# A change to a kernel

A Trainium2 kernel in raw Bass for eight cores. Each change is traced through the code before it is run; then its result is given, and at the end why.

## The inputs

From the reference program:

~~~python
kernel_name = 'mk_seq_postln_d1_jaxref_1024_d3841e'
def setup_inputs(seed: int = 0):
    np.random.seed(seed)
    _w = jnp.asarray
    def _L0_attn_setup():
        import jax, jax.numpy as jnp
        import numpy as np
        import math
        B, T, C = (2, 2048, 1024)
        H = 16
        D = C // H
        def alibi_slopes(n_heads):
            start = 2.0 ** (-2.0 ** (-(math.log2(n_heads) - 3)))
            return jnp.asarray([start * start ** i for i in range(n_heads)], dtype=jnp.float32)
        key = jax.random.key(seed)
        ks = jax.random.split(key, 6)
        x = jax.random.normal(ks[0], (B, T, C), dtype=jnp.float32)
        W_attn = jax.random.normal(ks[1], (C, 3 * C), dtype=jnp.float32) * 0.02
        b_attn = jnp.zeros((3 * C,), dtype=jnp.float32)
        W_proj = jax.random.normal(ks[2], (C, C), dtype=jnp.float32) * 0.02
        b_proj = jnp.zeros((C,), dtype=jnp.float32)
        temperature = jnp.ones((1,), dtype=jnp.float32) * 2.0
        return {'x': x, 'W_attn': W_attn, 'b_attn': b_attn, 'W_proj': W_proj, 'b_proj': b_proj, 'temperature': temperature}
    _L0_attn_in = _L0_attn_setup()
    def _L0_ffn_setup():
        import jax, jax.numpy as jnp
        import numpy as np
        D_IN, D_HID = (1024, 4096)
        def _ternary(key, shape):
            return jax.random.randint(key, shape, -1, 2).astype(jnp.float32)
        def _tlin(x, w, s):
            return jnp.einsum('bsi,oi->bso', x, w) * s
        key = jax.random.key(seed)
        ks = jax.random.split(key, 12)
        inv = lambda fan: 1.0 / np.sqrt(fan).astype(np.float32)
        return {'x': jax.random.normal(ks[0], (4, 2048, D_IN), dtype=jnp.float32), 'w1_w': _ternary(ks[1], (D_HID, D_IN)), 'w1_s': jax.random.uniform(ks[2], (D_HID,), dtype=jnp.float32) * inv(D_IN), 'w2_w': _ternary(ks[3], (D_HID, D_IN)), 'w2_s': jax.random.uniform(ks[4], (D_HID,), dtype=jnp.float32) * inv(D_IN), 'h1_w': _ternary(ks[5], (D_HID, D_HID)), 'h1_s': jax.random.uniform(ks[6], (D_HID,), dtype=jnp.float32) * inv(D_HID), 'h2_w': _ternary(ks[7], (D_HID, D_HID)), 'h2_s': jax.random.uniform(ks[8], (D_HID,), dtype=jnp.float32) * inv(D_HID), 'w3_w': _ternary(ks[9], (D_IN, D_HID)), 'w3_s': jax.random.uniform(ks[10], (D_IN,), dtype=jnp.float32) * inv(D_HID)}
    _L0_ffn_in = _L0_ffn_setup()
    _d = {
        "L0_attn_x": _L0_attn_in["x"],
        "L0_attn_W_attn": _L0_attn_in["W_attn"],
        "L0_attn_b_attn": _L0_attn_in["b_attn"],
        "L0_attn_W_proj": _L0_attn_in["W_proj"],
        "L0_attn_b_proj": _L0_attn_in["b_proj"],
        "L0_attn_temperature": _L0_attn_in["temperature"],
        "L0_ffn_w1_w": _L0_ffn_in["w1_w"],
        "L0_ffn_w1_s": _L0_ffn_in["w1_s"],
        "L0_ffn_w2_w": _L0_ffn_in["w2_w"],
        "L0_ffn_w2_s": _L0_ffn_in["w2_s"],
        "L0_ffn_h1_w": _L0_ffn_in["h1_w"],
        "L0_ffn_h1_s": _L0_ffn_in["h1_s"],
        "L0_ffn_h2_w": _L0_ffn_in["h2_w"],
        "L0_ffn_h2_s": _L0_ffn_in["h2_s"],
        "L0_ffn_w3_w": _L0_ffn_in["w3_w"],
        "L0_ffn_w3_s": _L0_ffn_in["w3_s"],
    }
    _x0 = _d["L0_attn_x"]
    _d["L0_attn_x"] = jax.random.normal(jax.random.fold_in(jax.random.key(seed), 1), (4, 4096, 1024), dtype=_x0.dtype)
    del _x0
    return _d
~~~

## The kernel

This version passes the check below. Parts that the changes do not touch are left out, as marked.

~~~python
import math
import contextlib
import numpy as np
import ml_dtypes
import concourse.bass as bass
import concourse.mybir as mybir
from concourse.bass_utils import run_bass_kernel_spmd
F32 = mybir.dt.float32
BF16 = mybir.dt.bfloat16
AX = mybir.AxisListType
ALU = mybir.AluOpType
ACT = mybir.ActivationFunctionType
bf16 = ml_dtypes.bfloat16
B, T, C, H, D, HID = 4, 4096, 1024, 16, 64, 4096
NT = 2048
SUBS = ([0, 3, 4, 7, 8, 11, 12, 15], [1, 2, 5, 6, 9, 10, 13, 14])
NEG = -1.0e20
NSLOT = 4
NPT = 3
NST = 8
# ... lines 21 to 23 left out
P2 = []
for _J in range(4):
    P2 += [(_J, kt, 2, 0, 512) for kt in range(0, 8 * _J + 4, 2)]
    P2 += [(_J, 8 * _J + 4, 4, 256, 256)]
NR = len(P2)
assert len(P1) == 2 * NR
P2_END = [sum(p[0] <= J for p in P2) for J in range(4)]
# ... lines 31 to 36 stand in the diff
    WSLOTS += [("h", _p, k) for k in range(128)]
    WSLOTS += [("w3", _p, k) for k in range(16)]
WIDX = {w: n for n, w in enumerate(WSLOTS)}
WVAL, _tot = [], [0] * NW
for _n, _w in enumerate(WSLOTS):
    _tot[_n % NW] += 32 if _w[0] == "w12" else 16
    WVAL.append(_tot[_n % NW])
class Local:
    def __init__(self, sem):
        self.sem, self.n = sem, 0
    def inc(self, ins):
        self.n += 1
        ins.then_inc(self.sem, 1)
        return self.n
def _build():
    nc = bass.Bass("TRN2", target_bir_lowering=False)
    def inp(name, shape, dtype=F32):
        return nc.dram_tensor(name, list(shape), dtype, kind="ExternalInput")
    def scratch(name, shape, dtype):
        return nc.dram_tensor(name, list(shape), dtype, kind="Internal")
    xT_p = inp("xT_p", [C, T])
    x_own = inp("x_own", [NT, C])
    W_attn = inp("W_attn", [C, 3 * C])
# ... lines 60 to 66 left out
    h2T = inp("h2T", [HID, HID])
    w3T = inp("w3T", [HID, C])
    w3s = inp("w3s", [C])
    scales_in = inp("scales_in", [128, 4, 32])
    bqk_in = inp("bqk_in", [128, 2, 8])
# ... lines 72 to 79 stand in the diff
    x2_scr = scratch("x2_scr", [NT, C], F32)
    vec_scr = scratch("vec_scr", [17, NT], F32)
    rec_scr = scratch("rec_scr", [16, NT], F32)
    ctx = contextlib.ExitStack()
    stage = contextlib.ExitStack()
    def sbP(name, shape, dtype):
        return ctx.enter_context(nc.sbuf_tensor(name, list(shape), dtype))
    def sb(name, shape, dtype):
        return stage.enter_context(nc.sbuf_tensor(name, list(shape), dtype))
    id_bf = sbP("id_bf", [128, 128], BF16)
    tri1_sb = sbP("tri1_sb", [128, 128], BF16)
    tri2_sb = sbP("tri2_sb", [128, 128], BF16)
# ... lines 92 to 94 left out
    bk_sb = sbP("bk_sb", [128, 8], F32)
# ... lines 96 to 98 left out
    bproj_bc = sbP("bproj_bc", [128, C], F32)
    psum = ctx.enter_context(nc.psum_tensor("ps", [128, 4096], F32))
    psum_bf = psum.bitcast(BF16)
    def bank(i, p0=0, p1=128, off=0, n=512):
        return psum[p0:p1, 512 * i + off:512 * i + off + n]
    low = contextlib.ExitStack()
    x_fm = low.enter_context(nc.sbuf_tensor("x_fm", [128, 8, T], BF16))
    low.close()
    low = contextlib.ExitStack()
    y_all = low.enter_context(nc.sbuf_tensor("y_all", [128, 8, NT], BF16))
    Wp_sb = low.enter_context(nc.sbuf_tensor("Wp_sb", [128, 8, C], BF16))
# ... lines 110 to 112 left out
    x2bf = [low.enter_context(nc.sbuf_tensor(f"x2bf{i}", [128, C], BF16)) for i in range(4)]
# ... lines 114 to 117 left out
    V_all = sb("V_all", [128, 32, H, 65], BF16)
    wqk = contextlib.ExitStack()
    Wk_sb = wqk.enter_context(nc.sbuf_tensor("Wk_sb", [128, 8, C], BF16))
    Wq_sb = wqk.enter_context(nc.sbuf_tensor("Wq_sb", [128, 8, C], BF16))
    Wv_sb = wqk.enter_context(nc.sbuf_tensor("Wv_sb", [128, 8, C], BF16))
    bv_bc = wqk.enter_context(nc.sbuf_tensor("bv_bc", [128, C], F32))
    stag = [wqk.enter_context(nc.sbuf_tensor(f"stag{i}", [128, 512], BF16)) for i in range(NST)]
# ... lines 125 to 132 stand in the diff
    Mpart = sb("Mpart", [128, 2, 16, 8], F32)
    Mcols_bf = sb("Mcols_bf", [128, 16], BF16)
    Mt_sb = sb("Mt_sb", [16, 128], BF16)
    rsum = sb("rsum", [128, 16], F32)
    rrec = sb("rrec", [128, 16], F32)
# ... lines 138 to 141 left out
    a_buf = sb("a_buf", [128, 32, 1024], BF16)
    wring = [sb(f"wring{i}", [128, 2048], BF16) for i in range(NW)]
    w3s_bc = sb("w3s_bc", [128, C], F32)
    silu_t = sb("silu_t", [128, 1024], F32)
    lnst = sb("lnst", [128, 10, 16], F32)
    lnst2 = sb("lnst2", [128, 48], F32)
    outb = [sb(f"outb{i}", [128, C], F32) for i in range(2)]
    stage.close()
    a_f32 = a_buf.bitcast(F32)
# ... lines 151 to 160 stand in the diff
    def resid(q, half=None):
        return b_f32[:, 16 + 2 * q:18 + 2 * q, :] if half is None else b_f32[:, 16 + 2 * q + half, :]
    es = contextlib.ExitStack()
# ... lines 164 to 170 stand in the diff
    s_slot = [sem(f"slot{i}") for i in range(NSLOT)]
    s_p1, s_red, s_mbf, s_mini, s_mdma = sem("p1"), sem("red"), sem("mbf"), sem("mini"), sem("mdma")
# ... lines 173 to 179 stand in the diff
    s_w3s = sem("w3s")
    s_w = [sem(f"w{i}") for i in range(NW)]
    s_g1, s_g2, s_silu, s_glu = sem("g1"), sem("g2"), sem("silu"), sem("glu")
    s_h0, s_h1, s_gelu = sem("h0"), sem("h1"), sem("gelu")
    s_w3m, s_w3q, s_w3e, s_dloc = sem("w3m"), sem("w3q"), sem("w3e"), sem("dloc")
    s_res, s_zadd, s_sq = sem("res"), sem("zadd"), sem("sq")
    s_var2, s_sqrt2, s_fin, s_ob = sem("var2"), sem("sqrt2"), sem("fin"), sem("ob")
    s_out = [sem("out0"), sem("out1")]
# ... lines 188 to 193 left out
    def a_gpsimd(e):
        def x_block(j):
            e.dma_start(out=x_fm[:, :, 512 * j:512 * j + 512],
                        in_=xT_p[:, 512 * j:512 * j + 512].rearrange("(c q) m -> q c m", q=128)).then_inc(s_x[j], 16)
# ... lines 198 to 206 stand in the diff
        for j in range(2, 8):
            x_block(j)
        e.dma_start(out=Wv_sb[:], in_=W_attn[:, 2 * C:3 * C].rearrange("(c q) m -> q c m", q=128)).then_inc(s_wv, 16)
        e.dma_start(out=bproj_bc[:], in_=b_proj[None, :].broadcast_to([128, C])).then_inc(s_bp, 16)
        e.memset(V_all[:, :, :, 64:65], 1.0).then_inc(s_mini, 1)
    def a_sync(e):
# ... lines 213 to 215 left out
        e.dma_start(out=bk_sb[:], in_=bqk_in[:, 1, :]).then_inc(s_small, 16)
        e.dma_start(out=id_bf[:], in_=ident[:]).then_inc(s_small, 16)
        e.dma_start(out=tri1_sb[:], in_=tri1[:]).then_inc(s_small, 16)
        e.dma_start(out=tri2_sb[:], in_=tri2[:]).then_inc(s_small, 16)
# ... lines 220 to 223 left out
        e.dma_start(out=bv_bc[:], in_=b_attn[None, 2 * C:3 * C].broadcast_to([128, C])).then_inc(s_bv, 16)
        for g, (kind, oc, j) in enumerate(GROUPS):
            e.wait_ge(s_aev, g + 1)
            scr, col = (K_scr, 512 * j) if kind == "K" else (Q_scr, 512 * (j // 2))
# ... lines 228 to 248 stand in the diff
        e.wait_ge(s_wv, 16)
        for jt in range(32):
            for nh in range(2):
                n = 2 * jt + nh
                if n >= 4:
                    e.wait_ge(s_vev, n - 3)
                for c in range(8):
                    mm = e.matmul(bank(4 + n % 4), x_fm[:, c, 128 * jt:128 * jt + 128],
                                  Wv_sb[:, c, 512 * nh:512 * nh + 512], start=(c == 0), stop=(c == 7))
                mm.then_inc(s_vmm, 1)
    def a_scalar(e):
        e.wait_ge(s_small, 112)
        for g, (kind, oc, j) in enumerate(GROUPS):
            if g >= NST:
                e.wait_ge(s_st[g % NST], 16 * (g // NST))
            if kind == "Q" and g == 16:
# ... lines 265 to 271 stand in the diff
        e.wait_ge(s_small, 112)
        e.tensor_scalar_mul(tstat[0:1, 1:2], tstat[0:1, 0:1], 8.0).then_inc(s_pro, 1)
        e.wait_ge(s_pro, 1)
        e.reciprocal(tstat[0:1, 2:3], tstat[0:1, 1:2]).then_inc(s_pro, 1)
# ... lines 276 to 283 left out
        for jt in range(32):
            for nh in range(2):
                n = 2 * jt + nh
                e.wait_ge(s_vmm, n + 1)
                e.tensor_tensor(V_all[:, jt, 8 * nh:8 * nh + 8, 0:64], bank(4 + n % 4).rearrange("p (h c) -> p h c", c=64),
                                bv_bc[:, 512 * nh:512 * nh + 512].rearrange("p (h c) -> p h c", c=64), ALU.add).then_inc(s_vev, 1)
# ... lines 290 to 293 left out
    RING = []
    RING_AT = {}
    for _g in range(ROUNDS):
        _h, _r = divmod(_g, NR)
        items = [("max", _h - 1)] if _r == 1 and 1 <= _h <= H else []
        if _h < H:
            items += [("tile", _h, 2 * _r), ("tile", _h, 2 * _r + 1)]
# ... lines 301 to 315 stand in the diff
        load_head(1)
        e.wait_ge(s_vev, 64)
        load_head(2)
        load_head(3)
        for h in range(H):
            e.wait_ge(s_red, RING_NO[("max", h)] + 1)
            e.dma_start(out=Qh[h % NSLOT][64:65, :], in_=Mt_sb[:]).then_inc(s_slot[h % NSLOT], 16)
            if 1 <= h and h + 3 < H:
                load_head(h + 3)
    def b_tensor(e):
        def ring(n):
            what, h = RING[n][0], RING[n][1]
            i = h % NSLOT
            if n >= 2:
                e.wait_ge(s_red, n - 1)
            if what == "max":
                e.wait_ge(s_mbf, h + 1)
                mm = e.transpose(psum_bf[0:16, 1024 * (n % 2):1024 * (n % 2) + 128], Mcols_bf[:], id_bf[:])
            else:
                j, kt = P1[RING[n][2]]
# ... lines 336 to 345 stand in the diff
            i = h % NSLOT
            J, kt0, nt, q0, nq = P2[n]
            if n == 0:
                e.wait_ge(s_slot[i], slot_ready(h))
            if u >= 2:
                e.wait_ge(s_exp, u - 1)
# ... lines 352 to 363 stand in the diff
            J, kt0, nt, q0, nq = P2[n]
            m = 4 * h + J
            e.wait_ge(s_exp, u + 1)
            if kt0 == 0 and m >= 2:
# ... lines 368 to 375 stand in the diff
        for g in range(ROUNDS):
            u = g - NR - LAG
            its = RING_AT[g]
# ... lines 379 to 388 left out
    def b_vector(e):
        def recip(h):
# ... lines 391 to 394 left out
            e.reciprocal(rrec[:], rsum[:]).then_inc(s_rec, 1)
        e.memset(Mpart[:], 2.0 * NEG).then_inc(s_mini, 1)
        e.wait_ge(s_mini, 2)
        for g in range(ROUNDS):
            for n in RING_AT[g]:
                e.wait_ge(s_p1, n + 1)
                h = RING[n][1]
                if RING[n][0] == "max":
                    if h >= 1:
                        e.wait_ge(s_slot[(h - 1) % NSLOT], slot_ready(h - 1))
# ... lines 405 to 411 stand in the diff
            h, r = divmod(g, NR)
            if r == 12 and 2 <= h <= 16:
                recip(h - 2)
        recip(15)
    def b_scalar(e):
        def y_copy(m):
            h, J = divmod(m, 4)
            e.wait_ge(s_pv, NR * h + P2_END[J])
            if J == 0 and h >= 2:
                e.wait_ge(s_nrm, h - 1)
            e.copy(yst[h % 2][:, 512 * J:512 * J + 512], bank(6 + m % 2, p1=65)).then_inc(s_yev, 1)
        ends = {NR * h + P2_END[J] - 1: 4 * h + J for h in range(H) for J in range(4)}
        for u in range(NU + PVLAG):
            if u < NU:
                e.wait_ge(s_p2, u + 1)
# ... lines 427 to 433 stand in the diff
        e.wait_ge(s_vmm, 64)
        e.dma_start(out=Wp_sb[:], in_=W_proj.rearrange("(c q) m -> q c m", q=128)).then_inc(s_wp, 16)
        for h in range(H):
# ... lines 437 to 443 left out
            if h >= 1:
                e.wait_ge(s_nrm, h)
            e.dma_start(out=R_bc[:], in_=rec_scr[h:h + 1, :].broadcast_to([64, NT])).then_inc(s_rb, 16)
            e.wait_ge(s_rb, 32 * h + 32)
            if h % 2 == 0:
                e.tensor_tensor(y_all[0:64, h // 2, :], yst[h % 2][0:64, :], R_bc[:], ALU.mult).then_inc(s_nrm, 1)
            else:
                if h >= 3:
                    e.wait_ge(s_yodd, 16 * (h // 2))
                e.tensor_tensor(yodd[:], yst[h % 2][0:64, :], R_bc[:], ALU.mult).then_inc(s_nrm, 1)
                e.wait_ge(s_nrm, h + 1)
                e.dma_start(out=y_all[64:128, h // 2, :], in_=yodd[:]).then_inc(s_yodd, 16)
# ... lines 456 to 488 stand in the diff
        if k >= 2:
            e.wait_ge(s_fm, k - 1)
# ... lines 491 to 493 left out
        for c in range(8):
            mm = e.transpose(psum_bf[0:128, 1024 * b + 128 * c:1024 * b + 128 * (c + 1)], x2bf[k % 4][:, 128 * c:128 * c + 128], id_bf[:])
        mm.then_inc(s_tr, 1)
    def c_tensor(e):
        def proj(tt, ocs):
            for nh in range(2):
# ... lines 500 to 502 left out
                for oc in ocs:
                    mm = e.matmul(bank(b), y_all[:, oc, 128 * tt:128 * tt + 128], Wp_sb[:, oc, 512 * nh:512 * nh + 512],
# ... lines 505 to 511 left out
        for tt in range(3):
# ... lines 513 to 515 left out
        for tt in range(3):
            proj(tt, [7])
        for tt in range(3, 16):
# ... lines 519 to 525 left out
    def c_scalar(e):
        def square(tt):
            e.wait_ge(s_z, 2 * tt + 2)
            if tt >= 1:
                e.wait_ge(s_csq, tt)
            e.activation(silu_bf[:, 0:1024].rearrange("p (a b) -> p a b", a=2), z(tt), ACT.Square,
                         accum_out=lnst[:, 2, tt:tt + 1]).then_inc(s_csq, 1)
        def root(b):
            e.wait_ge(s_var, b + 1)
            e.activation(lnst[:, 7, 2 * b:2 * b + 2], lnst[:, 6, 2 * b:2 * b + 2], ACT.Sqrt).then_inc(s_sqrt, 1)
# ... lines 536 to 540 left out
        for tt in range(16):
# ... lines 542 to 553 left out
    def c_vector(e):
        loc = Local(s_cloc)
        L = lnst
        def var(b):
            t = slice(2 * b, 2 * b + 2)
            e.wait_ge(s_csq, 2 * b + 2)
            e.wait_ge(s_z, 4 * b + 4)
            loc.inc(e.tensor_tensor(L[:, 3, t], L[:, 0, t], L[:, 1, t], ALU.add))
            e.wait_ge(loc.sem, loc.n)
            loc.inc(e.tensor_scalar_mul(L[:, 2:4, t], L[:, 2:4, t], 1.0 / C))
            e.wait_ge(loc.sem, loc.n)
            loc.inc(e.tensor_tensor(L[:, 4, t], L[:, 3, t], L[:, 3, t], ALU.mult))
            e.wait_ge(loc.sem, loc.n)
            loc.inc(e.tensor_tensor(L[:, 4, t], L[:, 2, t], L[:, 4, t], ALU.subtract))
            e.wait_ge(loc.sem, loc.n)
            loc.inc(e.tensor_scalar_add(L[:, 5, t], L[:, 4, t], 1e-5))
            e.wait_ge(loc.sem, loc.n)
            e.reciprocal(L[:, 6, t], L[:, 5, t]).then_inc(s_var, 1)
        def rsigma(b):
            t = slice(2 * b, 2 * b + 2)
            e.wait_ge(s_sqrt, b + 1)
            loc.inc(e.tensor_tensor(L[:, 8, t], L[:, 7, t], L[:, 7, t], ALU.mult))
            e.wait_ge(loc.sem, loc.n)
            loc.inc(e.tensor_tensor(L[:, 8, t], L[:, 8, t], L[:, 5, t], ALU.mult))
            e.wait_ge(loc.sem, loc.n)
            loc.inc(e.tensor_scalar(L[:, 8, t], L[:, 8, t], -0.5, 1.5, ALU.mult, ALU.add))
            e.wait_ge(loc.sem, loc.n)
            loc.inc(e.tensor_tensor(L[:, 9, t], L[:, 7, t], L[:, 8, t], ALU.mult))
            e.wait_ge(loc.sem, loc.n)
        def normed(k):
# ... lines 584 to 595 stand in the diff
            if tt % 2 == 1 and tt >= 3:
                rsigma(tt // 2 - 1)
                normed(tt - 3)
                normed(tt - 2)
        var(7)
# ... lines 601 to 612 left out
    def w_load(e, n):
# ... lines 614 to 621 left out
        elif kind == "h":
            hT, o, half = (h1T, h2T)[k // 64], (k % 64) // 2, k % 2
            e.dma_start(out=w.rearrange("q (c m) -> q c m", m=128),
                        in_=hT[2048 * half:2048 * half + 2048, 128 * o:128 * o + 128]
                        .rearrange("(c q) m -> q c m", q=128)).then_inc(s_w[n % NW], 16)
        else:
            nh, c4 = k // 8, k % 8
            e.dma_start(out=w.rearrange("q (c m) -> q c m", m=512),
                        in_=w3T[512 * c4:512 * c4 + 512, 512 * nh:512 * nh + 512]
                        .rearrange("(c q) m -> q c m", q=128)).then_inc(s_w[n % NW], 16)
    def d_gpsimd(e):
        for n in range(NW, len(WSLOTS)):
            w_load(e, n)
    def d_sync(e):
        e.dma_start(out=w3s_bc[:], in_=w3s[None, :].broadcast_to([128, C])).then_inc(s_w3s, 16)
        for p in range(2):
            e.wait_ge(s_h1, 128 * p + 128)
            if p == 0:
                for i in range(4):
                    e.wait_ge(s_x2w[i], 64)
            for q in range(8):
                n = 8 * p + q
                e.dma_start(out=resid(q), in_=x2_scr[128 * n:128 * n + 128, :].rearrange("p (a b) -> p a b", a=2)).then_inc(s_res, 16)
# ... lines 645 to 651 stand in the diff
        for p in range(2):
            e.wait_ge(s_fm, 8 * p + 8)
            for o in range(32):
                sl = WIDX[("w12", p, o)]
                e.wait_ge(s_w[sl % NW], WVAL[sl])
                w = wring[sl % NW]
                for ts in range(2):
# ... lines 659 to 665 left out
                    for c in range(8):
                        mm = e.matmul(bank(ts), w[:, 128 * c:128 * c + 128],
# ... lines 668 to 676 left out
                    for c in range(8):
                        mm = e.matmul(bank(2 + ts), w[:, 1024 + 128 * c:1024 + 128 * c + 128],
# ... lines 679 to 683 left out
            for k in range(128):
                li, o, half = k // 64, (k % 64) // 2, k % 2
                src = (a_buf, b_buf)[li]
                sl = WIDX[("h", p, k)]
                e.wait_ge(s_w[sl % NW], WVAL[sl])
                w = wring[sl % NW]
                for ts in range(2):
# ... lines 691 to 699 left out
                    for c in range(16):
# ... lines 701 to 706 left out
                        mm = e.matmul(bank(bk), w[:, 128 * c:128 * c + 128], src[:, kk, 512 * ts:512 * ts + 512],
                                      start=(kk == 0), stop=(kk == 31))
                    if ts == 1:
# ... lines 710 to 716 stand in the diff
                w = wring[sl % NW]
                for cc in range(4):
                    c = 4 * c4 + cc
                    if nh == 0:
                        e.wait_ge(s_gelu, 128 * p + 64 + 2 * c + 2)
                    for q in range(8):
# ... lines 723 to 731 left out
                        mm = e.matmul(bank(q), a_buf[:, c, 128 * q:128 * q + 128], w[:, 512 * cc:512 * cc + 512],
                                      start=(c == 0), stop=(c == 31))
                        if c == 31:
# ... lines 735 to 740 stand in the diff
            if 8 * p + q >= 1:
                e.wait_ge(s_sq, 8 * p + q)
            e.activation(bproj_bf[:, 0:1024].rearrange("p (a b) -> p a b", a=2), zrow(q), ACT.Square,
                         accum_out=lnst2[:, 8 + q:9 + q]).then_inc(s_sq, 1)
# ... lines 745 to 750 stand in the diff
                    n = 64 * p + 2 * o + ts
                    m = 2 * o + ts
                    e.wait_ge(s_g1, n + 1)
                    if n >= 2:
                        e.wait_ge(s_glu, n - 1)
                    e.activation(silu_t[:, 512 * ts:512 * ts + 512], bank(ts), ACT.Silu, scale=scales[:, 0, o:o + 1]).then_inc(s_silu, 1)
# ... lines 757 to 762 left out
            for li, dst in enumerate((b_buf, a_buf)):
                for o in range(32):
                    for ts in range(2):
                        if ts == 0:
                            e.wait_ge(s_h0, 64 * p + 32 * li + o + 1)
                        else:
                            e.wait_ge(s_h1, 128 * p + 64 * li + 2 * o + 2)
                        if p == 1 and li == 0 and o == 0 and ts == 0:
# ... lines 771 to 779 stand in the diff
            if p == 0 and nh == 0 and q == 0:
                e.wait_ge(s_w3s, 16)
            e.wait_ge(s_w3q, 16 * p + 8 * nh + q + 1)
            e.scalar_tensor_tensor(zrow(q, nh), bank(q), 1.0, w3s_bc[:, 512 * nh:512 * nh + 512],
                                   ALU.mult, ALU.mult).then_inc(s_w3e, 1)
        def add_resid(p, nh, q):
            e.wait_ge(s_w3e, 16 * p + 8 * nh + q + 1)
            e.wait_ge(s_res, 128 * (p + 1))
            e.tensor_tensor_reduce(out=zrow(q, nh), in0=zrow(q, nh), in1=resid(q, nh), scale=1.0, scalar=0.0,
                                   op0=ALU.add, op1=ALU.add,
                                   accum_out=lnst2[:, 32 + 8 * nh + q:33 + 8 * nh + q]).then_inc(s_zadd, 1)
        def var(p):
            L = lnst2
            e.wait_ge(s_zadd, 16 * p + 16)
            e.wait_ge(s_sq, 8 * p + 8)
            loc.inc(e.tensor_tensor(L[:, 0:8], L[:, 32:40], L[:, 40:48], ALU.add))
            e.wait_ge(loc.sem, loc.n)
            loc.inc(e.tensor_scalar_mul(L[:, 0:16], L[:, 0:16], 1.0 / C))
            e.wait_ge(loc.sem, loc.n)
            loc.inc(e.tensor_tensor(L[:, 16:24], L[:, 0:8], L[:, 0:8], ALU.mult))
            e.wait_ge(loc.sem, loc.n)
            loc.inc(e.tensor_tensor(L[:, 8:16], L[:, 8:16], L[:, 16:24], ALU.subtract))
            e.wait_ge(loc.sem, loc.n)
            loc.inc(e.tensor_scalar_add(L[:, 8:16], L[:, 8:16], 1e-5))
            e.wait_ge(loc.sem, loc.n)
            e.reciprocal(L[:, 16:24], L[:, 8:16]).then_inc(s_var2, 1)
        def rsigma(p):
            L = lnst2
            e.wait_ge(s_sqrt2, p + 1)
            loc.inc(e.tensor_tensor(L[:, 32:40], L[:, 24:32], L[:, 24:32], ALU.mult))
            e.wait_ge(loc.sem, loc.n)
            loc.inc(e.tensor_tensor(L[:, 32:40], L[:, 32:40], L[:, 8:16], ALU.mult))
            e.wait_ge(loc.sem, loc.n)
# ... lines 813 to 818 stand in the diff
                e.wait_ge(loc.sem, loc.n)
            if n >= 2:
                e.wait_ge(s_out[q % 2], 16 * (n // 2))
            e.tensor_scalar(outb[q % 2].rearrange("p (a b) -> p a b", a=2), zrow(q), lnst2[:, q:q + 1],
                            lnst2[:, 40 + q:41 + q], ALU.subtract, ALU.mult).then_inc(s_ob, 1)
        for p in range(2):
            for o in range(32):
                for ts in range(2):
                    n = 64 * p + 2 * o + ts
                    m = 2 * o + ts
                    e.wait_ge(s_g2, n + 1)
                    e.wait_ge(s_silu, n + 1)
                    if n == 16:
                        for i in range(4):
                            e.wait_ge(s_x2w[i], 64)
                    e.scalar_tensor_tensor(a_buf[:, o, 512 * ts:512 * ts + 512], bank(2 + ts), scales[:, 1, o:o + 1],
                                           silu_t[:, 512 * ts:512 * ts + 512], ALU.mult, ALU.mult).then_inc(s_glu, 1)
                    if p == 1:
                        if m < 8:
                            add_resid(0, 1, m)
                        elif m == 10:
                            var(0)
                        elif m == 12:
                            rsigma(0)
                        elif 14 <= m < 22:
                            normed(0, m - 14)
            for q in range(8):
# ... lines 846 to 859 stand in the diff
            a_tensor(e)
            b_tensor(e)
            c_tensor(e)
# ... lines 863 to 891 left out
_slope0 = 2.0 ** (-2.0 ** (-(math.log2(H) - 3)))
_SLOPES = [_slope0 * _slope0 ** i for i in range(H)]
def _key_pos(half):
    subs = SUBS[half]
# ... lines 896 to 902 stand in the diff
    subs = SUBS[half]
# ... lines 904 to 910 stand in the diff
        r = _SLOPES[h] * k
        for i in range(3):
# ... lines 913 to 926 stand in the diff
           L0_attn_b_proj, L0_attn_temperature, L0_ffn_w1_w, L0_ffn_w1_s,
           L0_ffn_w2_w, L0_ffn_w2_s, L0_ffn_h1_w, L0_ffn_h1_s, L0_ffn_h2_w,
           L0_ffn_h2_s, L0_ffn_w3_w, L0_ffn_w3_s):
    global _NC
    if _NC is None:
# ... lines 932 to 934 left out
    shared = {
# ... lines 936 to 949 left out
        "bqk_in": np.ascontiguousarray(np.stack(
            [np.asarray(L0_attn_b_attn[0:1024], np.float32).reshape(8, 128).T,
             np.asarray(L0_attn_b_attn[1024:2048], np.float32).reshape(8, 128).T],
            axis=1)),
# ... lines 954 to 959 left out
    for c in range(8):
        b, half = c // 2, c % 2
        subs = SUBS[half]
        xo = np.concatenate([x[b, 256 * g:256 * g + 256, :] for g in subs], axis=0)
        ka, qa = consts_h[half]
# ... lines 965 to 979 left out
~~~

## The check

Each version is built for the chip and then run in the instruction-level simulator with its race detector on. The run must end, and the outputs must be finite and agree with the reference within bounds. A version can fail by a data race, a semaphore race, a deadlock, NaN or inf, wrong values, a read of memory that it has not written, or a refusal by the build. The simulator fills memory that was never written with NaN and refuses most reads of bytes that still belong to an earlier tile.

## Change 1, to the kernel above

~~~diff
--- before.py
+++ after.py
@@ -31,6 +31,7 @@
 NU = H * NR
 ROUNDS = NU + NR + LAG + PVLAG
 NW = 6
+LASTW = 4
 WSLOTS = []
 for _p in range(2):
     WSLOTS += [("w12", _p, o) for o in range(32)]
@@ -72,8 +73,8 @@
     ident = inp("ident", [128, 128], BF16)
     tri1 = inp("tri1", [128, 128], BF16)
     tri2 = inp("tri2", [128, 128], BF16)
-    kaug = inp("kaug", [H, 20, T], BF16)
-    qaug = inp("qaug", [20, NT], BF16)
+    kaug = inp("kaug", [H, 12, T], BF16)
+    qaug = inp("qaug", [12, NT], BF16)
     out_h = nc.dram_tensor("out", [NT, C], F32, kind="ExternalOutput")
     K_scr = scratch("K_scr", [H, 64, T], BF16)
     Q_scr = scratch("Q_scr", [H, 64, NT], BF16)
@@ -125,8 +126,8 @@
     wqk.close()
     Kh, Qh = [], []
     for i in range(NSLOT):
-        Kh.append(sb(f"Kh{i}", [84, T], BF16))
-        Qh.append(sb(f"Qh{i}", [84, NT], BF16))
+        Kh.append(sb(f"Kh{i}", [76, T], BF16))
+        Qh.append(sb(f"Qh{i}", [76, NT], BF16))
         if i == 1:
             R_bc = sb("R_bc", [64, NT], F32)
     PT = [sb(f"PT{i}", [128, 1024], BF16) for i in range(NPT)]
@@ -151,10 +152,7 @@
     silu_bf = silu_t.bitcast(BF16)
     bproj_bf = bproj_bc.bitcast(BF16)
     def z(tt):
-        i = 8 + 2 * (tt % 8)
-        return a_f32[:, i:i + 2, :]
-    def xb(tt):
-        i = 24 + 2 * (tt % 2)
+        i = 8 + 2 * ((tt % 12 + 5) % 10) if tt % 12 < 10 else 28 + 2 * (tt % 12 - 10)
         return a_f32[:, i:i + 2, :]
     def zrow(q, half=None):
         return b_f32[:, 2 * q:2 * q + 2, :] if half is None else b_f32[:, 2 * q + half, :]
@@ -164,7 +162,8 @@
     def sem(name):
         return es.enter_context(nc.semaphore(name))
     s_x = [sem(f"xl{j}") for j in range(8)]
-    s_wk, s_wq, s_wv = [sem("wk0"), sem("wk1")], [sem("wq0"), sem("wq1")], sem("wv")
+    s_x0c = [sem(f"x0c{c}") for c in range(8)]
+    s_wq, s_wv = [sem("wq0"), sem("wq1")], sem("wv")
     s_small, s_sbc, s_bv, s_pro = sem("small"), sem("sbcl"), sem("bv"), sem("pro")
     s_amm, s_aev, s_vmm, s_vev = sem("amm"), sem("aev"), sem("vmm"), sem("vev")
     s_st = [sem(f"st{i}") for i in range(NST)]
@@ -173,7 +172,7 @@
     s_p2, s_exp, s_pv, s_yev = sem("p2"), sem("exp"), sem("pv"), sem("yev")
     s_rs, s_rec, s_rw, s_rb, s_nrm, s_yodd = sem("rs"), sem("rec"), sem("rw"), sem("rb"), sem("nrm"), sem("yodd")
     s_wp, s_bp = sem("wp"), sem("bp")
-    s_xo = [sem("xo0"), sem("xo1")]
+    s_xo = [sem(f"xo{i}") for i in range(12)]
     s_xb, s_cmm, s_z, s_csq, s_cloc = sem("xb"), sem("cmm"), sem("z"), sem("csq"), sem("cloc")
     s_var, s_sqrt, s_x2, s_x2b, s_tr, s_fm = sem("var"), sem("sqrt"), sem("x2"), sem("x2b"), sem("tr"), sem("fm")
     s_x2w = [sem(f"x2w{i}") for i in range(4)]
@@ -198,9 +197,9 @@
         def w_half(dst, off, i, sems):
             e.dma_start(out=dst[:, :, 512 * i:512 * i + 512],
                         in_=W_attn[:, off + 512 * i:off + 512 * i + 512].rearrange("(c q) m -> q c m", q=128)).then_inc(sems[i], 16)
-        x_block(0)
-        w_half(Wk_sb, C, 0, s_wk)
-        w_half(Wk_sb, C, 1, s_wk)
+        for c in range(8):
+            e.dma_start(out=x_fm[:, c, 0:512], in_=xT_p[128 * c:128 * c + 128, 0:512]).then_inc(s_x0c[c], 16)
+            e.dma_start(out=Wk_sb[:, c, :], in_=W_attn[128 * c:128 * c + 128, C:2 * C]).then_inc(s_x0c[c], 16)
         x_block(1)
         w_half(Wq_sb, 0, 0, s_wq)
         w_half(Wq_sb, 0, 1, s_wq)
@@ -228,21 +227,26 @@
             e.dma_start(out=scr[2 * oc:2 * oc + 2, :, col:col + 512].rearrange("h d t -> (h d) t"),
                         in_=stag[g % NST][:]).then_inc(s_st[g % NST], 16)
     def a_tensor(e):
+        for c in range(8):
+            e.wait_ge(s_x0c[c], 32)
+            for oc in range(8):
+                mm = e.matmul(bank(oc), Wk_sb[:, c, 128 * oc:128 * oc + 128], x_fm[:, c, 0:512], start=(c == 0), stop=(c == 7))
+                if c == 7:
+                    mm.then_inc(s_amm, 1)
         for g, (kind, oc, j) in enumerate(GROUPS):
+            if g < 8:
+                continue
             if kind == "K" and oc == 0:
                 e.wait_ge(s_x[j], 16)
-            if j == 0 and oc % 4 == 0:
-                e.wait_ge(s_wk[oc // 4], 16)
             if kind == "Q" and j == 1 and oc % 4 == 0:
                 e.wait_ge(s_wq[oc // 4], 16)
-            if g >= 4:
-                e.wait_ge(s_aev, g - 3)
+            e.wait_ge(s_aev, g - 7 if g < 12 else g - 3)
             for c in range(8):
                 if kind == "K":
                     mm = e.matmul(bank(g % 4), Wk_sb[:, c, 128 * oc:128 * oc + 128], x_fm[:, c, 512 * j:512 * j + 512],
                                   start=(c == 0), stop=(c == 7))
                 else:
-                    own = x_fm[:, c, 512 * (j - 1):512 * (j + 1)].rearrange("p (a b) -> p a b", b=512)[:, :, 0:256]
+                    own = x_fm[:, c, 512 * (j - 1):512 * (j + 1)].rearrange("p (a b) -> p a b", b=512)[:, :, 256:512]
                     mm = e.matmul(bank(g % 4).rearrange("p (a b) -> p a b", b=256), Wq_sb[:, c, 128 * oc:128 * oc + 128], own,
                                   start=(c == 0), stop=(c == 7))
             mm.then_inc(s_amm, 1)
@@ -265,7 +269,7 @@
                 e.wait_ge(s_pro, 5)
             e.wait_ge(s_amm, g + 1)
             if kind == "K":
-                e.activation(stag[g % NST][:], bank(g % 4), ACT.Identity, bias=bk_sb[:, oc:oc + 1], scale=1.0).then_inc(s_aev, 1)
+                e.activation(stag[g % NST][:], bank(g if g < 8 else g % 4), ACT.Identity, bias=bk_sb[:, oc:oc + 1], scale=1.0).then_inc(s_aev, 1)
             else:
                 e.activation(stag[g % NST][:], bank(g % 4), ACT.Identity, bias=bq_s[:, oc:oc + 1], scale=sbc[:, 0:1]).then_inc(s_aev, 1)
     def a_vector(e):
@@ -301,15 +305,20 @@
         RING_AT[_g] = list(range(len(RING), len(RING) + len(items)))
         RING += items
     RING_NO = {it: n for n, it in enumerate(RING)}
+    def p1_width(j, kt):
+        return 384 if kt == j // 2 and j % 2 == 0 else 512
+    def unit_cut(n):
+        J, kt0, nt, q0, nq = P2[n]
+        return 128 if kt0 + nt in (8 * J + 4, 8 * J + 8) else 0
     def b_sync(e):
         def load_head(h):
             i = h % NSLOT
             if h >= NSLOT:
                 e.wait_ge(s_pv, NR * (h - NSLOT + 1))
             e.dma_start(out=Kh[i][0:64, :], in_=K_scr[h]).then_inc(s_slot[i], 16)
-            e.dma_start(out=Kh[i][64:84, :], in_=kaug[h]).then_inc(s_slot[i], 16)
+            e.dma_start(out=Kh[i][64:76, :], in_=kaug[h]).then_inc(s_slot[i], 16)
             e.dma_start(out=Qh[i][0:64, :], in_=Q_scr[h]).then_inc(s_slot[i], 16)
-            e.dma_start(out=Qh[i][64:84, :], in_=qaug[:]).then_inc(s_slot[i], 16)
+            e.dma_start(out=Qh[i][64:76, :], in_=qaug[:]).then_inc(s_slot[i], 16)
         for i in range(NST):
             e.wait_ge(s_st[i], 16 * (NG // NST))
         load_head(0)
@@ -336,10 +345,11 @@
                 if RING[n][2] == 0:
                     e.wait_ge(s_slot[i], slot_loads(h))
                 last = kt == j // 2
-                mm = e.matmul(bank(n % 2), Qh[i][0:84, 128 * j:128 * j + 128], Kh[i][0:84, 512 * kt:512 * kt + 512],
+                w = p1_width(j, kt)
+                mm = e.matmul(bank(n % 2, n=w), Qh[i][0:76, 128 * j:128 * j + 128], Kh[i][0:76, 512 * kt:512 * kt + w],
                               start=True, stop=not last)
                 if last:
-                    mm = e.matmul(bank(n % 2, off=128 * (j % 2), n=128), id_bf[:], tri1_sb[:], start=False, stop=True)
+                    mm = e.matmul(bank(n % 2, off=w - 128, n=128), id_bf[:], tri1_sb[:], start=False, stop=True)
             mm.then_inc(s_p1, 1)
         def scores(u):
             h, n = divmod(u, NR)
@@ -352,12 +362,12 @@
             for t in range(nt):
                 kt = kt0 + t
                 b, off = 2 + 2 * (u % 2) + (t * nq) // 512, (t * nq) % 512
-                tri = kt - 8 * J - (4 if q0 else 0)
-                tri = tri if tri in (0, 1) and kt >= 8 * J and (q0 or kt < 8 * J + 2) else None
-                mm = e.matmul(bank(b, off=off, n=nq), Kh[i][0:84, 128 * kt:128 * kt + 128],
-                              Qh[i][0:84, 512 * J + q0:512 * J + q0 + nq], start=True, stop=tri is None)
-                if tri is not None:
-                    mm = e.matmul(bank(b, off=off + 128 * tri, n=128), id_bf[:], tri2_sb[:], start=False, stop=True)
+                tri = unit_cut(n) and t >= nt - 2
+                c0 = unit_cut(n) if t == nt - 1 else 0
+                mm = e.matmul(bank(b, off=off, n=nq - c0), Kh[i][0:76, 128 * kt:128 * kt + 128],
+                              Qh[i][0:76, 512 * J + q0 + c0:512 * J + q0 + nq], start=True, stop=not tri)
+                if tri:
+                    mm = e.matmul(bank(b, off=off, n=128), id_bf[:], tri2_sb[:], start=False, stop=True)
             mm.then_inc(s_p2, 1)
         def values(u):
             h, n = divmod(u, NR)
@@ -368,8 +378,9 @@
                 e.wait_ge(s_yev, m - 1)
             for t in range(nt):
                 kt = kt0 + t
-                mm = e.matmul(bank(6 + m % 2, p1=65, off=q0, n=nq), V_all[:, kt, h, :], PT[u % NPT][:, nq * t:nq * t + nq],
-                              start=(kt == 0), stop=(kt == 8 * J + 7))
+                c0 = unit_cut(n) if t == nt - 1 else 0
+                mm = e.matmul(bank(6 + m % 2, p1=65, off=q0 + c0, n=nq - c0), V_all[:, kt, h, :],
+                              PT[u % NPT][:, nq * t:nq * t + nq - c0], start=(kt == 0), stop=(kt == 8 * J + 7))
             mm.then_inc(s_pv, 1)
         e.wait_ge(s_aev, NG)
         e.wait_ge(s_small, 112)
@@ -405,7 +416,7 @@
                     e.tensor_copy(Mt_sb[:], psum_bf[0:16, 1024 * (n % 2):1024 * (n % 2) + 128]).then_inc(s_red, 1)
                 else:
                     j, kt = P1[RING[n][2]]
-                    e.reduce_max(Mpart[:, h % 2, j, kt:kt + 1], bank(n % 2), axis=AX.X).then_inc(s_red, 1)
+                    e.reduce_max(Mpart[:, h % 2, j, kt:kt + 1], bank(n % 2, n=p1_width(j, kt)), axis=AX.X).then_inc(s_red, 1)
                     if RING[n][2] == 2 * NR - 1:
                         e.wait_ge(s_red, n + 1)
                         e.reduce_max(Mcols_bf[:], Mpart[:, h % 2], axis=AX.X).then_inc(s_mbf, 1)
@@ -427,7 +438,8 @@
                 if u >= NPT:
                     e.wait_ge(s_pv, u - NPT + 1)
                 b0 = 2 + 2 * (u % 2)
-                e.activation(PT[u % NPT][:], psum[:, 512 * b0:512 * b0 + 1024], ACT.Exp).then_inc(s_exp, 1)
+                w = 1024 - unit_cut(u % NR)
+                e.activation(PT[u % NPT][:, 0:w], psum[:, 512 * b0:512 * b0 + w], ACT.Exp).then_inc(s_exp, 1)
             if u - PVLAG in ends:
                 y_copy(ends[u - PVLAG])
     def b_gpsimd(e):
@@ -456,33 +468,41 @@
     TLAG = 5
     def c_gpsimd(e):
         def add_bias(tt):
-            e.wait_ge(s_xo[tt % 2], 16 * (tt // 2 + 1))
-            e.tensor_tensor(xb(tt), xb(tt), bproj_bc[:].rearrange("p (a b) -> p a b", a=2), ALU.add).then_inc(s_xb, 1)
+            e.wait_ge(s_xo[tt % 12], 16 * (tt // 12 + 1))
+            e.tensor_tensor(z(tt), z(tt), bproj_bc[:].rearrange("p (a b) -> p a b", a=2), ALU.add).then_inc(s_xb, 1)
         e.wait_ge(s_bp, 16)
-        add_bias(0)
-        add_bias(1)
+        for tt in range(5):
+            add_bias(tt)
         e.wait_ge(s_pv, NU)
         e.wait_ge(s_nrm, H)
         for n in range(NW):
             w_load(e, n)
-        for tt in range(2, 16):
+        for tt in range(5, 16):
             add_bias(tt)
     def c_sync(e):
         def load_x(tt):
-            if tt >= 2:
-                e.wait_ge(s_z, 2 * (tt - 1))
-            e.dma_start(out=xb(tt), in_=x_own[128 * tt:128 * tt + 128, :].rearrange("p (a b) -> p a b", a=2)).then_inc(s_xo[tt % 2], 16)
+            if tt >= 12:
+                e.wait_ge(s_x2w[tt % 4], 16 * ((tt - 12) // 4 + 1))
+                e.wait_ge(s_x2b, tt - 11)
+            e.dma_start(out=z(tt), in_=x_own[128 * tt:128 * tt + 128, :].rearrange("p (a b) -> p a b", a=2)).then_inc(s_xo[tt % 12], 16)
         def store(tt):
             e.wait_ge(s_x2, tt + 1)
             e.dma_start(out=x2_scr[128 * tt:128 * tt + 128, :].rearrange("p (a b) -> p a b", a=2), in_=z(tt)).then_inc(s_x2w[tt % 4], 16)
         e.wait_ge(s_pv, 14 * NR)
-        load_x(0)
-        load_x(1)
-        for tt in range(2, 16):
+        for tt in range(5):
             load_x(tt)
-            if tt >= 4:
-                store(tt - 4)
+        e.wait_ge(s_pv, NU)
+        for tt in range(5, 10):
+            load_x(tt)
+        e.wait_ge(s_nrm, H)
+        load_x(10)
+        load_x(11)
+        for tt in range(5):
+            store(tt)
         for tt in range(12, 16):
+            load_x(tt)
+            store(tt - 7)
+        for tt in range(9, 16):
             store(tt)
     def c_transpose(e, k):
         e.wait_ge(s_x2b, k + 1)
@@ -584,12 +604,9 @@
             e.tensor_scalar(z(k), z(k), L[:, 3, k:k + 1], L[:, 9, k:k + 1], ALU.subtract, ALU.mult).then_inc(s_x2, 1)
         for tt in range(16):
             e.wait_ge(s_xb, tt + 1)
-            if tt >= 8:
-                e.wait_ge(s_x2w[tt % 4], 16 * ((tt - 8) // 4 + 1))
-                e.wait_ge(s_x2b, tt - 7)
             for nh in range(2):
                 e.wait_ge(s_cmm, 2 * tt + nh + 1)
-                e.tensor_tensor_reduce(out=z(tt)[:, nh, :], in0=bank(2 * (tt % 3) + nh), in1=xb(tt)[:, nh, :], scale=1.0,
+                e.tensor_tensor_reduce(out=z(tt)[:, nh, :], in0=bank(2 * (tt % 3) + nh), in1=z(tt)[:, nh, :], scale=1.0,
                                        scalar=0.0, op0=ALU.add, op1=ALU.add, accum_out=L[:, nh, tt:tt + 1]).then_inc(s_z, 1)
             if tt % 2 == 0 and tt >= 2:
                 var(tt // 2 - 1)
@@ -645,7 +662,10 @@
             for q in range(8):
                 n = 8 * p + q
                 e.wait_ge(s_ob, n + 1)
-                e.dma_start(out=out_h[128 * n:128 * n + 128, :], in_=outb[q % 2][:]).then_inc(s_out[q % 2], 16)
+                if p == 0:
+                    e.dma_start(out=out_h[128 * n:128 * n + 128, :], in_=outb[q % 2][:]).then_inc(s_out[q % 2], 16)
+                else:
+                    e.dma_start(out=out_h[128 * n:128 * n + 128, :].rearrange("p (a b) -> p a b", a=2), in_=zrow(q)).then_inc(s_out[q % 2], 16)
         for i in range(2):
             e.wait_ge(s_out[i], 128)
     def d_tensor(e):
@@ -710,7 +730,7 @@
                         mm.then_inc(s_h1, 1)
                     elif half == 1:
                         mm.then_inc(s_h0, 1)
-            for k in range(16):
+            for k in range(16 - LASTW * p):
                 nh, c4 = k // 8, k % 8
                 sl = WIDX[("w3", p, k)]
                 e.wait_ge(s_w[sl % NW], WVAL[sl])
@@ -735,6 +755,18 @@
                             mm.then_inc(s_w3q, 1)
                 if c4 < 7:
                     mm.then_inc(s_w3m, 1)
+            if p == 1:
+                for k in range(16 - LASTW, 16):
+                    sl = WIDX[("w3", p, k)]
+                    e.wait_ge(s_w[sl % NW], WVAL[sl])
+                for q in range(8):
+                    for k in range(16 - LASTW, 16):
+                        w = wring[WIDX[("w3", p, k)] % NW]
+                        for cc in range(4):
+                            c = 4 * (k % 8) + cc
+                            mm = e.matmul(bank(q), a_buf[:, c, 128 * q:128 * q + 128], w[:, 512 * cc:512 * cc + 512],
+                                          start=False, stop=(c == 31))
+                    mm.then_inc(s_w3q, 1)
     def d_scalar(e):
         def square(p, q):
             e.wait_ge(s_zadd, 16 * p + 8 + q + 1)
@@ -745,6 +777,9 @@
         def root(p):
             e.wait_ge(s_var2, p + 1)
             e.activation(lnst2[:, 24:32], lnst2[:, 16:24], ACT.Sqrt).then_inc(s_sqrt2, 1)
+        def root_pair(b):
+            e.wait_ge(s_var2, b + 2)
+            e.activation(lnst2[:, 24 + 2 * b:26 + 2 * b], lnst2[:, 16 + 2 * b:18 + 2 * b], ACT.Sqrt).then_inc(s_sqrt2, 1)
         for p in range(2):
             for o in range(32):
                 for ts in range(2):
@@ -771,9 +806,10 @@
                             e.wait_ge(s_ob, 8)
                         e.activation(dst[:, o, 512 * ts:512 * ts + 512], bank(4 + 2 * (o % 2) + ts), ACT.Gelu,
                                      scale=scales[:, 2 + li, o:o + 1]).then_inc(s_gelu, 1)
-        for q in range(8):
-            square(1, q)
-        root(1)
+        for b in range(4):
+            square(1, 2 * b)
+            square(1, 2 * b + 1)
+            root_pair(b)
     def d_vector(e):
         loc = Local(s_dloc)
         def scale_out(p, nh, q):
@@ -813,6 +849,38 @@
             loc.inc(e.tensor_scalar(L[:, 32:40], L[:, 32:40], -0.5, 1.5, ALU.mult, ALU.add))
             e.wait_ge(loc.sem, loc.n)
             loc.inc(e.tensor_tensor(L[:, 40:48], L[:, 24:32], L[:, 32:40], ALU.mult))
+        def var_pair(b):
+            L = lnst2
+            t, sq, ve, rt, s0, s1 = [slice(o + 2 * b, o + 2 * b + 2) for o in (0, 8, 16, 24, 32, 40)]
+            e.wait_ge(s_zadd, 24 + 2 * b + 2)
+            e.wait_ge(s_sq, 8 + 2 * b + 2)
+            loc.inc(e.tensor_tensor(L[:, t], L[:, s0], L[:, s1], ALU.add))
+            e.wait_ge(loc.sem, loc.n)
+            loc.inc(e.tensor_scalar_mul(L[:, t], L[:, t], 1.0 / C))
+            loc.inc(e.tensor_scalar_mul(L[:, sq], L[:, sq], 1.0 / C))
+            e.wait_ge(loc.sem, loc.n)
+            loc.inc(e.tensor_tensor(L[:, ve], L[:, t], L[:, t], ALU.mult))
+            e.wait_ge(loc.sem, loc.n)
+            loc.inc(e.tensor_tensor(L[:, sq], L[:, sq], L[:, ve], ALU.subtract))
+            e.wait_ge(loc.sem, loc.n)
+            loc.inc(e.tensor_scalar_add(L[:, sq], L[:, sq], 1e-5))
+            e.wait_ge(loc.sem, loc.n)
+            e.reciprocal(L[:, ve], L[:, sq]).then_inc(s_var2, 1)
+        def rsigma_pair(b):
+            L = lnst2
+            t, sq, ve, rt, s0, s1 = [slice(o + 2 * b, o + 2 * b + 2) for o in (0, 8, 16, 24, 32, 40)]
+            e.wait_ge(s_sqrt2, b + 2)
+            loc.inc(e.tensor_tensor(L[:, s0], L[:, rt], L[:, rt], ALU.mult))
+            e.wait_ge(loc.sem, loc.n)
+            loc.inc(e.tensor_tensor(L[:, s0], L[:, s0], L[:, sq], ALU.mult))
+            e.wait_ge(loc.sem, loc.n)
+            loc.inc(e.tensor_scalar(L[:, s0], L[:, s0], -0.5, 1.5, ALU.mult, ALU.add))
+            e.wait_ge(loc.sem, loc.n)
+            loc.inc(e.tensor_tensor(L[:, s1], L[:, rt], L[:, s0], ALU.mult))
+            e.wait_ge(loc.sem, loc.n)
+            for q in (2 * b, 2 * b + 1):
+                e.tensor_scalar(zrow(q), zrow(q), lnst2[:, q:q + 1], lnst2[:, 40 + q:41 + q],
+                                ALU.subtract, ALU.mult).then_inc(s_ob, 1)
         def normed(p, q):
             n = 8 * p + q
             if q == 0:
@@ -846,14 +914,17 @@
                 scale_out(p, 0, q)
             for q in range(8):
                 add_resid(p, 0, q)
-            for q in range(8):
-                scale_out(p, 1, q)
-        for q in range(8):
-            add_resid(1, 1, q)
-        var(1)
-        rsigma(1)
-        for q in range(8):
-            normed(1, q)
+            if p == 0:
+                for q in range(8):
+                    scale_out(p, 1, q)
+        for b in range(4):
+            for q in (2 * b, 2 * b + 1):
+                scale_out(1, 1, q)
+                add_resid(1, 1, q)
+            if b >= 1:
+                rsigma_pair(b - 1)
+            var_pair(b)
+        rsigma_pair(3)
     with nc.Block() as block:
         @block.tensor
         def _(e):
@@ -896,7 +967,7 @@
     out = []
     for p in range(8):
         own = subs[p]
-        for g in (own, 4 * p + 1 - own):
+        for g in (4 * p + 1 - own, own):
             out.append(256 * g + np.arange(256))
     return np.concatenate(out)
 def _host_consts(half):
@@ -904,7 +975,7 @@
     pos = _key_pos(half)
     idx = np.arange(T)
     pair, part = idx // 512, (idx % 512) // 128
-    ka = np.zeros((H, 20, T), dtype=bf16)
+    ka = np.zeros((H, 12, T), dtype=bf16)
     ka[:, 0, :] = bf16(-1.0)
     k = pos.astype(np.float64)
     for h in range(H):
@@ -913,14 +984,12 @@
             ka[h, 1 + i] = r.astype(np.float32).astype(bf16)
             r = r - ka[h, 1 + i].astype(np.float64)
     q = np.arange(NT)
-    qa = np.zeros((20, NT), dtype=np.float32)
+    qa = np.zeros((12, NT), dtype=np.float32)
     qa[1:4] = 1.0
     for p in range(8):
-        ka[:, 4 + p, :] = ((pair == p) & (part >= 2)).astype(np.float32)
-        ka[:, 12 + p, :] = ((pair == p) & (part == 1)).astype(np.float32)
+        ka[:, 4 + p, :] = ((pair == p) & (part < 2)).astype(np.float32)
         if subs[p] % 2 == 0:
             qa[4 + p, 256 * p:256 * p + 256] = NEG
-        qa[12 + p, 256 * p:256 * p + 128] = NEG
     return ka, qa.astype(bf16)
 _NC = None
 def kernel(L0_attn_x, L0_attn_W_attn, L0_attn_b_attn, L0_attn_W_proj,
~~~

### Trace

1. Hunks, in order.
 - `LASTW = 4` is new. `kaug`/`qaug` go from 20 to 12 rows, and `Kh`/`Qh` from 84 to 76 partitions.
 - `z(tt)` becomes a 12-slot map in `a_f32`; `xb` goes.
 - `s_x0c[8]` replaces `s_wk`; `s_xo` grows from 2 to 12.
 - The first x block and Wk load per chunk c. Eight K groups run c-outer over banks 0-7; Q takes columns 256:512.
 - The K evacuation reads `bank(g)` for g < 8.
 - `p1_width`/`unit_cut` narrow the scores, values, exp and max. The triangle positions move.
 - Phase C loads x_own straight into `z`, with new load and store orders.
 - d_sync stores pass 1 from `zrow`. The last four w3 slots run q-outer. Pass 1 statistics go in pairs on `lnst2`.
 - The host puts own keys second in each pair.

2. Phase A start. Each c issues two DMAs, each +16 on its own `s_x0c[c]`, and the tensor queue waits for 32, the full total. `s_x[0]` no longer gets an increment; is it still waited for? Groups below 8 are skipped by `continue`. The first printed wait is for K with j ≥ 1, given that groups 0-7 are K at j = 0, as the old `j == 0` wait and `g == 16` for Q imply (GROUPS is left out).

3. Phase A banks. Groups 0-7 fill banks 0-7 and signal `s_amm` in oc order.
 - g = 8 rewrites bank 0 after `s_aev` ≥ 1; g = 11 rewrites bank 3 after 4.
 - g = 12 rewrites bank 0 after 9, which is group 8's evacuation.
 - V starts on banks 4-7, last read by groups 4-7. The tensor queue has by then waited for 9 and more, so those reads are over.
 - One group per bank is open, so a `start` clears no neighbour's bits.

4. Masks. Pair p now has parts 0,1 foreign and parts 2,3 own. `own` takes 256:512 of each block, a [128,2,256] view, which agrees with the host order.
 - P1, j = 0, kt = 0: width 384, triangle at 256. That is part 2; part 3 is cut.
 - j = 1: width 512, triangle at 384; part 2 is whole.
 - j = 15, kt = 7: 512 likewise.
 - The foreign half gets NEG through row 4+p where own is even. The foreign block is then 2p+1, in the future.
 - The old row 12+p hid the second own tile from the first 128 queries. The cut now does that.

5. P2 units.
 - J = 0, (0,2): its end 2 is neither 4 nor 8, so it is uncut and kt = 0 initialises all 512 columns of the value bank.
 - (2,2): tile 2 has 512 queries with its triangle at 0. Tile 3 has queries 128:512 at bank offset 0 with its triangle at 0.
 - (4,4): tile 6 has its triangle at bank b+1 offset 0. Tile 7 has 128 columns at offset 256.
 - Both cut units fill columns 0..895 contiguously; exp covers 896. `values` reads `nq*t` to `nq*t+nq-c0`, at most 896, into `off=q0+c0`. No stale PT column is read.
 - J = 3 ends at 28 and 32, with the same shapes. The second `start=True` in a bank comes after the first group's triangle matmul, so no partial sum is lost.

6. Kh/Qh rows. The matmuls use 0:76 and the loads fill 0:64 and 64:76. Row 64 is still the max row. There are still four loads of 16 each, so the slot counts stand.

7. `z` slots. tt = 0..4 gives rows 18..27; 5..9 gives 8..17; 10, 11 gives 28..31; 12..15 reuses the slots of 0..3. The highest row is 31 of 32.
 - Which phase B tensors lie there? The allocations before `a_buf` are left out, so the address is not provable.
 - If 32 KiB precede it in the stage (the width of a [128,8,2048] bf16 buffer), V_all (66,560 bytes) covers rows up to 16.5. Kh0, Qh0, Kh1, Qh1 cover up to 28.5, and R_bc up to 32.5.
 - The waits then fit: `14 * NR` for rows 18..27 (slots 0 and 1 finished with heads 12 and 13), `NU` for 8..17, `s_nrm` ≥ H for 28..31. No printed line contradicts this.

8. Chain per tile: load, `s_xo[tt%12]`, in-place bias add on gpsimd, `s_xb`, in-place reduce on vector. The removed vector waits on `s_x2w` and `s_x2b` move to `load_x(12..15)`, upstream of the same writes. The next `s_xo[0]` increment comes only after tile 0 has been consumed.

9. Can `load_x(12)` pass too soon? It waits `s_x2w[0]` ≥ 16, while store(0) and store(4), both issued before it, increment that semaphore. The Trainium skill's DMA page warns that two DMAs in flight on one semaphore can mix their engine counts.
 - Nothing waits for store(0) before store(4) is issued. store(0) is issued at `s_x2` ≥ 1 and store(4) at `s_x2` ≥ 5, after several more tiles, so the overlap is possible, not certain.
 - For tt = 13, `s_x2w[1]` can similarly see store(5), issued just before.
 - The earlier code had the same overlap (vector at tt = 8 against store(4)) and ran clean. That lowers the odds of a report but does not close the hazard.

10. Phase C progress. Stores 0..4 need normed(4), done at tt = 7. store(5..8) need normed up to 8, at tt = 11. Vector reaches tt = 11 with loads 0..11 alone, so no cycle. Stores 9..15 complete the set, and each `s_x2w` ends at 64.

11. w3, p = 1. The main loop runs k = 0..11. Slots 12..15 replace 6..9, already consumed, so the four waits are met without releasing anything later. Per q, c = 16..31 accumulates with `start=False` onto bank q, begun at k = 8. One `s_w3q` per q gives 8 + 8.

12. Statistics, p = 1.
 - `s_zadd` reaches 24 before nh = 1; `var_pair(0)` waits 26 and the last waits 32.
 - `s_sq` waits run 10..16. `s_var2` and `s_sqrt2` run 2..5 after pass 0's 1.
 - Vector waits for root b-1 after its `var_pair(b-1)`; scalar needs only that, so no cycle.
 - Columns 2b, 2b+1 of each block of 8 are disjoint between pairs. The two adjacent scalings touch different columns and are followed by a full `loc` wait.

13. Output. `zrow(q)` is scaled in place after `s_sq` shows its square read finished, then `s_ob` releases the store. `s_out` totals 8 × 16 = 128 each; intermediate waits belong to pass 0 only.

14. Weighing. No certain fault was found. The riskiest access is the load into `z(12)`; it is guarded by `e.wait_ge(s_x2w[tt % 4], ...)` together with `s_x2b`, with the shared semaphore as a remaining possible semaphore race. Second is the unseen address of `a_buf`. The forecast is a pass.

Verdict before the run: it passes the check (chance of passing: 75 in 100).

### Result

The version failed with a semaphore race.

~~~text
SemaphoreRace: SP (I-29125) waits for semaphore $179 x2w0 >= 16, which can be met by SP (I-29116) (incremented it to 16) and also by SP (I-29124) (incremented it to 32): on hardware the wait may pass after either.
~~~

## Trying a fix

Step 9 found it: I-29116 is `store(0)`, I-29124 `store(4)`, I-29125 the wait of `load_x(12)`. `load_x(13)` to `load_x(15)` repeat it with `store(5)` to `store(7)`. Each `store(tt - 8)` must follow the wait in `load_x(tt)`; reordering needs no new semaphore.

~~~diff
--- before.py
+++ after.py
@@ -498,10 +498,10 @@
         load_x(10)
         load_x(11)
-        for tt in range(5):
+        for tt in range(4):
             store(tt)
         for tt in range(12, 16):
             load_x(tt)
-            store(tt - 7)
-        for tt in range(9, 16):
+            store(tt - 8)
+        for tt in range(8, 16):
             store(tt)
     def c_transpose(e, k):
~~~

Each wait for 16 now has one earlier store on its semaphore, and the next is issued behind it. The sixteen stores still leave 64 on each `s_x2w`. Loads 0 to 11 carry the vector queue past the normalisation that `store(7)` needs, so no cycle arises. The remaining risk is a fault that the stop hid, chiefly the unseen placement of the `z` rows or the later pass 1 code. Chance of passing: 82 in 100.

The patched version passed the check.

The run confirms that issuing `store(4)` to `store(7)` behind the waits of `load_x(12)` to `load_x(15)` cures the race; it was not run on a chip. The cause's "must follow" is too strong: a wait for `store(0)` before `store(4)` is issued would also order the pair. The patch adds no wait and gives up only the issue of those four stores ahead of the matching loads. The whole direct load into `z` stays.

## Why change 1 failed

For a wait for at least a count, an increment that it did not count is safe when ordered after the wait, or after the increments that it counted. This is settled from the tools' source. `store(4)` had neither order: it was issued before the wait, and it waits only on `s_x2`, which does not show that `store(0)` has landed. The patch supplies the first order.

Before the change the wait stood on the vector queue, at tt = 8. There `store(4)` was issued only after `load_x(5)`, itself issued behind `store(0)`, had been waited for through `s_xo`, `s_xb` and `s_z`.

The wait could also pass early on a chip. The Trainium skill's DMA page says that engines finish independently and that two DMAs in flight on one semaphore can fill the count early. Eight engines posting for both stores make 16 while others have not yet posted for `store(0)`, and `load_x(12)` could then be issued before that store has finished with `z(0)`. That does not show that bytes of `z(0)` would be overwritten early: within one ring a later packet's write comes after an earlier packet's read, and across engines nothing is ordered. How the packets of the two DMAs are spread was not traced, and neither version was run on a chip.

The trace in hindsight. Step 9 found the pair at tt = 12 and then discounted it: "The earlier code had the same overlap (vector at tt = 8 against store(4)) and ran clean." That treated two placements as one. Earlier the wait stood on the vector queue, which does not issue the stores; after the change the SP queue issued `store(4)` and only then waited for 16. The detector's pass of the earlier placement was no evidence for the new one.

"Possible, not certain" was also the wrong measure: a semaphore race needs only that a later increment, ordered neither after the wait nor after the counted one, can also supply the count, and the printed order of `c_sync` shows that. Step 9 listed tt = 12 and 13 but omitted 14 and 15, whose waits followed `store(6)` and `store(7)`. Step 14 then counted the ambiguous wait as the guard. The unresolved address in step 7 did not surface as a fault in the patched version.

To carry over. When a change moves a wait on a shared DMA semaphore, list every increment of it that can be outstanding at the new place. If a later DMA can also supply the count, and is ordered neither after the wait nor after the counted DMA, forecast a semaphore race, even where an older placement passed.
